# Early Exp table call on ScalarE, and reordered feed-forward quantise and transpose steps on VectorE and TensorE

A Trainium2 kernel in raw Bass, reviewed for correctness before it was run.

## The reference

~~~python
import numpy as np
import jax
import jax.numpy as jnp
def _softmax(x, axis=-1):
    return jax.nn.softmax(x, axis=axis)
def _gelu(x):
    return jax.nn.gelu(x, approximate=True)
def _silu(x):
    return jax.nn.silu(x)
def _sigmoid(x):
    return jax.nn.sigmoid(x)
def _layernorm(x, axis=-1, eps=1e-05):
    m = jnp.mean(x, axis=axis, keepdims=True)
    v = jnp.var(x, axis=axis, keepdims=True)
    return (x - m) / jnp.sqrt(v + eps)
def _scatter_add(tgt, idx, src, axis=0):
    return tgt.at[idx].add(src)
def _segment_sum(src, seg, n):
    return jax.ops.segment_sum(src, seg, n)
kernel_name = 'mk_xattn_ffn_d1_seqx_r4_89c59a'
def setup_inputs(seed: int=0):
    np.random.seed(seed)
    _w = jnp.asarray
    def _rec_inputs():
        import jax
        import jax.numpy as jnp
        _rk = jax.random.key(seed)
        x = 7.22e-05 + 1 * jax.random.normal(jax.random.fold_in(_rk, 1), (8, 256, 512), jnp.float32)
        _lenS = 256 - jax.random.randint(jax.random.fold_in(_rk, 7), (8,), 0, max(1, 256 // 4) + 1, jnp.int32)
        _lenS2 = 256 - jax.random.randint(jax.random.fold_in(_rk, 8), (8,), 0, max(1, 256 // 4) + 1, jnp.int32)
        _ctx_2048P = jax.random.normal(jax.random.fold_in(_rk, 11), (8, 16, 512), jnp.float32)
        _ctx_2048c = jax.random.dirichlet(jax.random.fold_in(_rk, 511), 0.3 * jnp.ones((16,), jnp.float32), (8, 256))
        _ctx_2048t = jnp.einsum('bsk,bkd->bsd', _ctx_2048c, _ctx_2048P)
        _ctx_2048t = _ctx_2048t * jax.lax.rsqrt(jnp.mean(jnp.square(_ctx_2048t)) + 1e-12) * 0.953939
        ctx_2048 = 4.13588e-05 + 0.999923 * (_ctx_2048t + 0.3 * jax.random.normal(jax.random.fold_in(_rk, 611), (8, 256, 512), jnp.float32))
        _validS = jnp.arange(256)[None, :] < _lenS[:, None]
        _validS2 = jnp.arange(256)[None, :] < _lenS2[:, None]
        _causal = jnp.tril(jnp.ones((256, 256), dtype=bool))
        mask_SxS2_bc0 = jnp.logical_not(jnp.broadcast_to(_validS2[0:1, :], (256, 256)))
        mask_BxS2_bk0 = jnp.logical_not(jnp.broadcast_to(_validS2[:, :], (8, 256)))
        return (x, ctx_2048, mask_SxS2_bc0, mask_BxS2_bk0)
    x, ctx_2048, mask_SxS2_bc0, mask_BxS2_bk0 = _rec_inputs()
    def _L0_xattn_setup():
        import jax, jax.numpy as jnp
        import numpy as np
        B, LQ, LKV = (4, 256, 256)
        HID, H, G = (512, 32, 8)
        HD = HID // H
        HPG = H // G
        key = jax.random.key(seed)
        ks = jax.random.split(key, 10)
        s = 0.02
        inp = {'X': jax.random.normal(ks[0], (B, LQ, HID), jnp.float32), 'encoder_output': jax.random.normal(ks[1], (B, LKV, HID), jnp.float32), 'causal_mask': jnp.triu(jnp.ones((LQ, LKV), bool), 1), 'padding_mask': jnp.zeros((B, LKV), bool).at[B // 2:, LKV - LKV // 4:].set(True), 'Wq': jax.random.normal(ks[2], (HID, HID), jnp.float32) * s, 'bq': jnp.zeros((HID,), jnp.float32), 'Wk': jax.random.normal(ks[3], (G * HD, HID), jnp.float32) * s, 'bk': jnp.zeros((G * HD,), jnp.float32), 'Wv': jax.random.normal(ks[4], (G * HD, HID), jnp.float32) * s, 'bv': jnp.zeros((G * HD,), jnp.float32), 'Wo': jax.random.normal(ks[5], (HID, HID), jnp.float32) * s, 'bo': jnp.zeros((HID,), jnp.float32)}
        return inp
    _L0_xattn_all = _L0_xattn_setup()
    _L0_xattn_in = {k: v for k, v in _L0_xattn_all.items() if k in ('Wq', 'bq', 'Wk', 'bk', 'Wv', 'bv', 'Wo', 'bo')}
    del _L0_xattn_all
    def _L0_ffn_setup():
        import jax, jax.numpy as jnp
        import numpy as np
        EPS = 1e-05
        def rms_norm(x):
            return x * jax.lax.rsqrt(jnp.mean(x * x, axis=-1, keepdims=True) + EPS)
        def act_quant(x):
            scale = 127.0 / jnp.clip(jnp.max(jnp.abs(x), axis=-1, keepdims=True), 1e-05)
            q = jnp.clip(jnp.round(x * scale), -128.0, 127.0) / scale
            return x + jax.lax.stop_gradient(q - x)
        def weight_quant(w):
            scale = 1.0 / jnp.clip(jnp.mean(jnp.abs(w)), 1e-05)
            q = jnp.clip(jnp.round(w * scale), -1.0, 1.0) / scale
            return w + jax.lax.stop_gradient(q - w)
        def bitlinear158(x, w, b):
            xq = act_quant(rms_norm(x))
            wq = weight_quant(w)
            return jnp.einsum('bsd,od->bso', xq, wq) + b
        def layer_norm(x, g, b):
            mu = jnp.mean(x, axis=-1, keepdims=True)
            var = jnp.mean((x - mu) ** 2, axis=-1, keepdims=True)
            return (x - mu) * jax.lax.rsqrt(var + EPS) * g + b
        key = jax.random.key(seed)
        ks = jax.random.split(key, 3)
        d, inner = (512, 2048)
        x = jax.random.normal(ks[0], (4, 512, d), dtype=jnp.float32)
        w1 = jax.random.normal(ks[1], (inner, d), dtype=jnp.float32) * 0.02
        b1 = jnp.zeros((inner,), jnp.float32)
        ln_g = jnp.ones((inner,), jnp.float32)
        ln_b = jnp.zeros((inner,), jnp.float32)
        w2 = jax.random.normal(ks[2], (d, inner), dtype=jnp.float32) * 0.02
        b2 = jnp.zeros((d,), jnp.float32)
        return {'x': x, 'w1': w1, 'b1': b1, 'ln_g': ln_g, 'ln_b': ln_b, 'w2': w2, 'b2': b2}
    _L0_ffn_all = _L0_ffn_setup()
    _L0_ffn_in = {k: v for k, v in _L0_ffn_all.items() if k in ('w1', 'b1', 'ln_g', 'ln_b', 'w2', 'b2')}
    del _L0_ffn_all
    return {'x': x, 'ctx_2048': ctx_2048, 'mask_SxS2_bc0': mask_SxS2_bc0, 'mask_BxS2_bk0': mask_BxS2_bk0, 'L0_xattn_Wq': _L0_xattn_in['Wq'], 'L0_xattn_bq': _L0_xattn_in['bq'], 'L0_xattn_Wk': _L0_xattn_in['Wk'], 'L0_xattn_bk': _L0_xattn_in['bk'], 'L0_xattn_Wv': _L0_xattn_in['Wv'], 'L0_xattn_bv': _L0_xattn_in['bv'], 'L0_xattn_Wo': _L0_xattn_in['Wo'], 'L0_xattn_bo': _L0_xattn_in['bo'], 'L0_ffn_w1': _L0_ffn_in['w1'], 'L0_ffn_b1': _L0_ffn_in['b1'], 'L0_ffn_ln_g': _L0_ffn_in['ln_g'], 'L0_ffn_ln_b': _L0_ffn_in['ln_b'], 'L0_ffn_w2': _L0_ffn_in['w2'], 'L0_ffn_b2': _L0_ffn_in['b2']}
def reference(x, ctx_2048, mask_SxS2_bc0, mask_BxS2_bk0, L0_xattn_Wq, L0_xattn_bq, L0_xattn_Wk, L0_xattn_bk, L0_xattn_Wv, L0_xattn_bv, L0_xattn_Wo, L0_xattn_bo, L0_ffn_w1, L0_ffn_b1, L0_ffn_ln_g, L0_ffn_ln_b, L0_ffn_w2, L0_ffn_b2):
    import jax
    import jax.numpy as jnp
    def _L0_xattn_ref(X, encoder_output, causal_mask, padding_mask, Wq, bq, Wk, bk, Wv, bv, Wo, bo):
        import jax, jax.numpy as jnp
        import numpy as np
        B, LQ, LKV = (4, 256, 256)
        HID, H, G = (512, 32, 8)
        HD = HID // H
        HPG = H // G
        b = X.shape[0]
        q = X @ Wq.T + bq
        k = encoder_output @ Wk.T + bk
        v = encoder_output @ Wv.T + bv
        q = q.reshape(b, LQ, G, HPG, HD).transpose(0, 2, 3, 1, 4)
        k = k.reshape(b, LKV, G, HD).transpose(0, 2, 1, 3)
        v = v.reshape(b, LKV, G, HD).transpose(0, 2, 1, 3)
        scores = jnp.einsum('bgrqd,bgkd->bgrqk', q, k) / jnp.sqrt(jnp.float32(HD))
        scores = jnp.where(causal_mask[None, None, None, :, :], -jnp.inf, scores)
        scores = jnp.where(padding_mask[:, None, None, None, :], -jnp.inf, scores)
        w = jax.nn.softmax(scores, axis=-1)
        out = jnp.einsum('bgrqk,bgkd->bgrqd', w, v)
        out = out.reshape(b, H, LQ, HD).transpose(0, 2, 1, 3).reshape(b, LQ, HID)
        return out @ Wo.T + bo
    def _L0_ffn_ref(x, w1, b1, ln_g, ln_b, w2, b2):
        import jax, jax.numpy as jnp
        import numpy as np
        EPS = 1e-05
        def rms_norm(x):
            return x * jax.lax.rsqrt(jnp.mean(x * x, axis=-1, keepdims=True) + EPS)
        def act_quant(x):
            scale = 127.0 / jnp.clip(jnp.max(jnp.abs(x), axis=-1, keepdims=True), 1e-05)
            q = jnp.clip(jnp.round(x * scale), -128.0, 127.0) / scale
            return x + jax.lax.stop_gradient(q - x)
        def weight_quant(w):
            scale = 1.0 / jnp.clip(jnp.mean(jnp.abs(w)), 1e-05)
            q = jnp.clip(jnp.round(w * scale), -1.0, 1.0) / scale
            return w + jax.lax.stop_gradient(q - w)
        def bitlinear158(x, w, b):
            xq = act_quant(rms_norm(x))
            wq = weight_quant(w)
            return jnp.einsum('bsd,od->bso', xq, wq) + b
        def layer_norm(x, g, b):
            mu = jnp.mean(x, axis=-1, keepdims=True)
            var = jnp.mean((x - mu) ** 2, axis=-1, keepdims=True)
            return (x - mu) * jax.lax.rsqrt(var + EPS) * g + b
        h = jax.nn.silu(bitlinear158(x, w1, b1))
        h = jax.nn.gelu(h, approximate=False)
        h = layer_norm(h, ln_g, ln_b)
        return bitlinear158(h, w2, b2)
    x = x + _L0_xattn_ref(_layernorm(x, axis=-1), ctx_2048, mask_SxS2_bc0, mask_BxS2_bk0, L0_xattn_Wq, L0_xattn_bq, L0_xattn_Wk, L0_xattn_bk, L0_xattn_Wv, L0_xattn_bv, L0_xattn_Wo, L0_xattn_bo)
    x = x + _L0_ffn_ref(_layernorm(x, axis=-1), L0_ffn_w1, L0_ffn_b1, L0_ffn_ln_g, L0_ffn_ln_b, L0_ffn_w2, L0_ffn_b2)
    return x
_drawn_inputs = setup_inputs
def setup_inputs(seed=0):
    import zlib
    import numpy as np
    out = dict(_drawn_inputs(seed))
    spreads = {'L0_xattn_bq': (0.0, 0.601),
     'L0_xattn_bk': (0.0, 0.8),
     'L0_xattn_bv': (0.0, 0.1),
     'L0_xattn_bo': (0.0, 0.1),
     'L0_ffn_b1': (0.0, 0.1),
     'L0_ffn_ln_g': (1.0, 0.2),
     'L0_ffn_ln_b': (0.0, 0.1),
     'L0_ffn_b2': (0.0, 0.1)}
    factors = {'L0_xattn_Wq': 3.478, 'L0_xattn_Wk': 3.467}
    for name, (base, spread) in spreads.items():
        noise = np.random.default_rng([zlib.crc32(name.encode()), seed]).standard_normal(out[name].shape)
        drawn = base * np.exp(spread * noise) if base else spread * noise
        out[name] = jnp.asarray(drawn.astype(out[name].dtype))
    for name, factor in factors.items():
        out[name] = (out[name] * factor).astype(out[name].dtype)
    return out
~~~

## The kernel before

This version passed the check below.

Parts that the change does not touch are left out, as marked.

~~~python
from contextlib import ExitStack
import concourse.bass as bass
from concourse import mybir
ALU = mybir.AluOpType
ACT = mybir.ActivationFunctionType
AX = mybir.AxisListType
F32 = mybir.dt.float32
BF16 = mybir.dt.bfloat16
U8 = mybir.dt.uint8
I32 = mybir.dt.int32
P = 128
B, T, D = 8, 256, 512
TT = T // P
H, G, HD = 32, 8, 16
R = H // G
KD = D // P
INNER = 2048
KI = INNER // P
NC = INNER // 512
TERMS = [(0, 0), (0, 1), (0, 2), (1, 0), (1, 1), (2, 0)]
ROWS_SPLIT = len(TERMS) * HD
ROW_MASK = ROWS_SPLIT
ROW_MAX = ROWS_SPLIT + 1
ROWS_1 = ROWS_SPLIT + 1
ROWS_2 = ROWS_SPLIT + 4
BIG = 1e30
MAGIC = 1.5 * 2.0 ** 23
EPS = 1e-5
QMIN = 1e-5
PT_SLOTS = 4
ROW_LOADS = 7
CONSTANTS = {"-1/2": -0.5, "-1": -1.0, "eps": EPS, "127": 127.0, "1": 1.0, "1/inner": 1.0 / INNER,
             "-1/inner": -1.0 / INNER}
def wait_for(eng, sem, value):
    if isinstance(value, int) and value <= 0:
        return
    eng.wait_ge(sem, value)
def build(nc, x, ctxT, mask_q, mask_k, mask_row0, pad, wq, wkv, wo, bq, bk, bv, bo,
          w1, b1, ln_g, ln_b, w2, b2, out):
    with ExitStack() as ctx:
        def sb(name, shape, dt=F32):
            return ctx.enter_context(nc.sbuf_tensor(name, shape, dt))
        def ps(name, shape, dt=F32):
            return ctx.enter_context(nc.psum_tensor(name, shape, dt))
        def sem(name):
            return ctx.enter_context(nc.semaphore(name))
        wq_sb = sb("wq_sb", [P, KD, D])
        wkv_sb = sb("wkv_sb", [P, KD, 2 * P])
        wo_sb = sb("wo_sb", [P, R, D])
        w1t = sb("w1t", [P, KD, INNER], BF16)
        w2t = sb("w2t", [P, KI, D], BF16)
        bq_sb = sb("bq_sb", [P, R])
        bq_scaled = sb("bq_scaled", [P, R])
        bk_sb = sb("bk_sb", [P, 1])
        bv_bc = sb("bv_bc", [P, P])
        bo_bc = sb("bo_bc", [P, D])
        b2_bc = sb("b2_bc", [P, D])
        b1_rows = sb("b1_rows", [P, INNER], BF16)
        g_bc = sb("g_bc", [P, INNER])
        b_bc = sb("b_bc", [P, INNER])
        ident = sb("ident", [P, P])
        identb = sb("identb", [P, P], BF16)
        ones = sb("ones", [P, P])
        mneg_q = sb("mneg_q", [P, TT, T], BF16)
        mneg_k = sb("mneg_k", [P, TT, T], BF16)
        const = sb("const", [P, len(CONSTANTS)])
        wz = sb("wz", [P, 2])
        carrier = sb("carrier", [P, 1])
        wscale = sb("wscale", [P, 2])
        winv = sb("winv", [P, 2])
        flag_f = sb("flag_f", [P, 2])
        flag_i = sb("flag_i", [P, 1], I32)
        x_sb = sb("x_sb", [P, TT, D])
        xb_sb = sb("xb_sb", [P, TT, D])
        ctx_sb = sb("ctx_sb", [P, KD, T])
        xnT = sb("xnT", [P, KD, T])
        qk = sb("qk", [P, R + 1, T])
        part = sb("part", [P, 3, R + 1, T], BF16)
        Q = sb("Q", [P, G, R, T], BF16)
        K = sb("K", [P, G, T], BF16)
        v_sb = sb("v_sb", [P, TT, P])
        vaug = sb("vaug", [P, TT, G, 2 * HD])
        negm = sb("negm", [P, TT, H])
        probe = sb("probe", [P, TT, H])
        mrest = sb("mrest", [P, TT, H])
        mpart = sb("mpart", [P, TT, 3, H], BF16)
        mT = sb("mT", [3 * H, T], BF16)
        PT = sb("PT", [P, PT_SLOTS, R, T])
        o_raw = sb("o_raw", [P, 4, T])
        num = sb("num", [P, 4, T])
        rec = sb("rec", [P, 4, T])
        denc = sb("denc", [P, 2, 32])
        ln1 = sb("ln1", [P, TT, 6])
        mv1 = sb("mv1", [P, TT, 2])
        rs1 = sb("rs1", [P, TT, 2])
        x1 = sb("x1", [P, TT, D])
        x1b = sb("x1b", [P, TT, D])
        hn = rec[:].rearrange("p g t -> p (g t)").rearrange("p (t n) -> p t n", t=TT)
        xq = sb("xq", [P, TT, D], BF16)
        xqT = sb("xqT", [P, KD, T], BF16)
        inv6 = sb("inv6", [P, TT, P], BF16)
# ... lines 102 to 110 left out
        s3 = sb("s3", [P, 8, TT])
        z2 = sb("z2", [P, TT])
        masks_u8 = xqT[:].rearrange("p k t -> p (k t)").bitcast(U8)
        mq_u8 = masks_u8[:, 0:2 * T].rearrange("p (t n) -> p t n", t=TT)
        mk_u8 = masks_u8[:, 2 * T:4 * T].rearrange("p (t n) -> p t n", t=TT)
        m0_u8 = masks_u8[:, 4 * T:5 * T]
        pad_u8 = masks_u8[0:B, 5 * T:6 * T]
        dcol = sb("dcol", [P, 1])
        wsum_c = sb("wsum_c", [P, 2, 16])
        wsum = sb("wsum", [P, 2])
        mdiff = x1b[:, 0, :].rearrange("p (t n) -> p t n", t=TT)
        negf = x1b[0:B, 1, 0:T]
        negk = x1[:, :, :].rearrange("p t n -> p (t n)").bitcast(BF16)[0:B, :].rearrange(
            "p (g n) -> p g n", g=G)
        b1_in = o_raw[:, 0, 0:16]
        b1_rest = o_raw[:, 1, 0:16]
        b1_part = o_raw[:, 2, 0:24].bitcast(BF16).rearrange("p (c n) -> p c n", c=3)
        S0 = ps("S0", [P, R, T])
        S1 = ps("S1", [P, R, T])
        PV = ps("PV", [P, R, T])
        ST = [S0, S1]
        RING_1 = [S0, S1, PV]
        FF = ps("FF", [P, 2, 512])
        PVw = PV[:, :, :].rearrange("p r t -> p (r t)")
        FFw = FF[:, :, :].rearrange("p r t -> p (r t)")
        FFr = FFw.rearrange("p (r t) -> p r t", r=R)
        q_d = nc.dram_tensor("q_d", (3, HD, G, R * T), BF16, kind="Internal").ap()
        k_d = nc.dram_tensor("k_d", (3, HD, G, T), BF16, kind="Internal").ap()
        m_d = nc.dram_tensor("m_d", (3, H * T), BF16, kind="Internal").ap()
        neg_d = nc.dram_tensor("neg_d", (B, G * T), BF16, kind="Internal").ap()
        b1_d = nc.dram_tensor("b1_d", (3, INNER), BF16, kind="Internal").ap()
        o_d = nc.dram_tensor("o_d", (2, P, 4 * T), F32, kind="Internal").ap()
        rec_d = nc.dram_tensor("rec_d", (2, R, 4 * T), F32, kind="Internal").ap()
        names = """w_kv w_q w_bias w_masks w_one w_two w_b1 c_ident c_ones c_identb c_row c_vones c_const
        c_zero k_dif k_dcol k_flagp k_flag k_flag2 k_neg k_negd k_mneg k_flagi k_bq k_b1 k_b1d k_b1r
        w_chunk w_z carried w_sum w_tot w_mean w_inv w_step w1_done w2_done
        x_in ctx_in xr_in xb_made ln1_st ln1_mv ln1_ve ln1_rs xn_made xnT_ps xnT_made
        kv_ps k_made v_made v_placed q_ps q_made p1_made r1_made p2_made p3_made q0_out q1_out q2_out k0_out k1_out k2_out rows_in0 rows_in1
        s1_ps max_made m_a m_b m_c m_d1 m_e m_f mT_ps mT_made m_out m_in
        s2_ps pt_made pv_made o_made o_out num_in den_in denr rec_out rec_in on_made wo_ps x1_made
        ln2_st ln2_mv x1b_made a_1 a_2 a_3 a_4 a_5 a_6 hn_made amax_made b_1 b_2 b_3 b_4 b_5 b_6 b_7 b_8 b_9
        xq_a xqT_ps inv_ps xqT_made inv_made f1_ps silu_made gelu_made mu_made sqd_made
        e_1 e_2 e_3 g_made y_made sq_made hmax_made
        d_1 d_2 d_3 d_4 d_5 d_6 d_7 d_8 hs_made hq_made hqT_ps hqT_made f2_ps
        out_made out_stored""".split()
        S = {n: sem(n) for n in names}
        block = ctx.enter_context(nc.Block())
        def over_batches(eng, body):
            def valid(b):
                return b if 0 <= b < B else None
            for n in range(-1, 3):
                body(valid(n), valid(n + 1), valid(n - 1), valid(n - 2))
            with eng.Fori(3, B - 1) as n:
                body(n, n + 1, n - 1, n - 2)
            for n in range(B - 1, B + 2):
                body(valid(n), valid(n + 1), valid(n - 1), valid(n - 2))
        def at_start(b):
            return isinstance(b, int) and b == 0
        @block.sync
        def _(sp):
            sp.dma_start(x_sb[:], x[0]).then_inc(S["x_in"], 16)
            sp.dma_start(wkv_sb[:], wkv).then_inc(S["w_kv"], 16)
            sp.dma_start(ctx_sb[:], ctxT[0]).then_inc(S["ctx_in"], 16)
            sp.dma_start(wq_sb[:], wq).then_inc(S["w_q"], 16)
            sp.dma_start(bq_sb[:], bq).then_inc(S["w_bias"], 16)
            sp.dma_start(bk_sb[:], bk).then_inc(S["w_bias"], 16)
            sp.dma_start(bv_bc[:], bv.partition_broadcast(P)).then_inc(S["w_bias"], 16)
            sp.dma_start(mq_u8, mask_q).then_inc(S["w_masks"], 16)
            sp.dma_start(mk_u8, mask_k).then_inc(S["w_masks"], 16)
            sp.dma_start(m0_u8, mask_row0.partition_broadcast(P)).then_inc(S["w_masks"], 16)
            sp.dma_start(pad_u8, pad).then_inc(S["w_masks"], 16)
            sp.dma_start(b1_in, b1.rearrange("o (p n) -> (o p) n", p=P)).then_inc(S["w_b1"], 16)
            sp.dma_start(work[:], w1).then_inc(S["w_chunk"], 16)
            def load_attention(a):
# ... lines 185 to 246 left out
            def weights_and_biases():
                for to, of in ((bo_bc, bo), (b2_bc, b2), (g_bc, ln_g), (b_bc, ln_b)):
                    sp.dma_start(to[:], of.partition_broadcast(P)).then_inc(S["w_two"], 16)
                sp.dma_start(wo_sb[:], wo).then_inc(S["w_one"], 16)
                sp.wait_ge(S["k_b1"], 3)
                sp.dma_start(b1_d.rearrange("c (p n) -> p c n", p=P), b1_part).then_inc(S["k_b1d"], 16)
# ... lines 253 to 256 left out
            def body(c, a, f, t):
                if a is not None and not at_start(a):
                    load_attention(a)
                if t is not None and not at_start(t):
                    store(t - 1)
                if c is not None:
# ... lines 263 to 274 left out
                if at_start(a):
                    sp.wait_ge(S["c_row"], 2)
                if a is not None:
                    rows_back(a, 0)
# ... lines 279 to 294 left out
        def _(pool):
            pool.memset(ident[:], 0.0).then_inc(S["c_ident"], 1)
            pool.wait_ge(S["c_ident"], 1)
            pool.affine_select(out=ident[:], in_=ident[:], compare_op=ALU.not_equal, fill=1.0,
                               base=0, pattern=[[-1, P]], channel_multiplier=1).then_inc(S["c_ident"], 1)
            for n, value in enumerate(CONSTANTS.values()):
                pool.memset(const[:, n:n + 1], value).then_inc(S["c_const"], 1)
            def cst(name, shape=(P, TT)):
                n = list(CONSTANTS).index(name)
                c = const[:, n:n + 1]
                return c.broadcast_to(list(shape)) if len(shape) == 2 else c.unsqueeze(2).broadcast_to(list(shape))
            pool.wait_ge(S["c_const"], len(CONSTANTS))
            def tt(out_, in0, in1, op, signal):
                pool.tensor_tensor(out_, in0, in1, op).then_inc(S[signal], 1)
# ... lines 309 to 313 left out
            def residual(c):
                if at_start(c):
                    pool.wait_ge(S["w_two"], 64)
                pool.wait_ge(S["xr_in"], 16 * c + 16)
                tt(xb_sb[:], xb_sb[:], bo_bc[:].unsqueeze(1).broadcast_to([P, TT, D]), ALU.add, "xb_made")
# ... lines 319 to 379 left out
            def norm_3(f):
# ... lines 381 to 385 left out
                tt(st[:, 4, :], st[:, 3, :], cst("-1/2"), ALU.pow, "e_3")
            def scale_2(t):
                pool.wait_ge(S["sq_made"], 2 * t + 2)
                tt(s3[:, 4, :], s3[:, 2, :], cst("1/inner"), ALU.mult, "d_1")
# ... lines 390 to 404 left out
            def body(c, a, f, t):
# ... lines 406 to 409 left out
                if at_start(a):
                    pool.wait_ge(S["ln1_rs"], 1)
                    pool.memset(Q[96:ROWS_2, :, :, :], 1.0).then_inc(S["c_row"], 1)
                    pool.wait_ge(S["c_row"], 1)
                    pool.memset(K[96:ROWS_2, :, :], 1.0).then_inc(S["c_row"], 1)
                    pool.wait_ge(S["c_row"], 2)
                    pool.memset(vaug[:], 1.0).then_inc(S["c_vones"], 1)
                    pool.wait_ge(S["c_vones"], 1)
                    pool.memset(inv6[:], 0.0).then_inc(S["c_zero"], 1)
                    pool.wait_ge(S["c_zero"], 1)
                    pool.memset(b1_rows[:], 0.0).then_inc(S["c_zero"], 1)
                    pool.wait_ge(S["c_zero"], 2)
                if t is not None:
                    residual_2(t)
                    scale_2(t)
                if f is not None:
                    norm_2(f)
# ... lines 427 to 435 left out
        def _(pe):
            def mask_flag():
                pe.wait_ge(S["c_ones"], 1)
                pe.wait_ge(S["k_dcol"], 1)
                pe.matmul(PV[:, 0, 0:1], ones[:], dcol[:], start=True, stop=True).then_inc(S["k_flagp"], 1)
# ... lines 441 to 444 left out
            def project_kv(a):
                if at_start(a):
                    pe.wait_ge(S["w_kv"], 16)
                pe.wait_ge(S["ctx_in"], 16 * a + 16)
                wait_for(pe, S["silu_made"], 8 * (a - 2))
                wait_for(pe, S["out_made"], 2 * (a - 3))
                if isinstance(a, int) and a in (1, 2):
                    pe.wait_ge(S["w_mean"], 3 * a)
                for k in range(KD):
# ... lines 454 to 461 left out
            def turn_x(a):
                if at_start(a):
                    pe.wait_ge(S["c_ident"], 2)
                pe.wait_ge(S["xn_made"], 2 * a + 2)
                pe.wait_ge(S["k_made"], a + 1)
# ... lines 467 to 472 left out
            def project_q(a):
                if at_start(a):
                    pe.wait_ge(S["w_q"], 16)
                pe.wait_ge(S["xnT_made"], a + 1)
                for r in range(R):
# ... lines 478 to 481 left out
            def scores_1(a, n, masked):
# ... lines 483 to 494 left out
                for r in range(R):
                    if masked and r % 2 == 0:
                        pe.matmul(to[:, r:r + 2, :], identb[:],
                                  mneg_q[:, t, :].unsqueeze(1).broadcast_to([P, 2, T]),
# ... lines 499 to 537 left out
            def project_out(f, t, c):
                if at_start(f):
                    pe.wait_ge(S["w_one"], 16)
                if t == 0:
                    pe.wait_ge(S["on_made"], f + 1)
# ... lines 543 to 549 left out
            def turn_xq(f, a):
                if at_start(f):
                    pe.wait_ge(S["c_identb"], 1)
                pe.wait_ge(S["xq_a"], 3 * f + 3)
                if a is not None:
# ... lines 555 to 569 left out
            def layer_1(f, n, t_batch):
# ... lines 571 to 585 left out
                pe.matmul(FF[:, n % 2, :], inv6T[:, t * P:(t + 1) * P], b1_rows[:, cols],
                          start=False, stop=True).then_inc(S["f1_ps"], 1)
            def turn_hq(t, n, f):
                tok, half = n // 2, n % 2
                pe.wait_ge(S["hq_made"], 2 * t + tok + 1)
# ... lines 591 to 601 left out
                                        hq[:, tok, (8 * half + k) * P:(8 * half + k + 1) * P], identb[:])
                last.then_inc(S["hqT_ps"], 1)
            def layer_2(t, n, f):
                tok, quarter = n // 4, n % 4
                if at_start(t) and n == 0:
                    pe.wait_ge(S["w2_done"], 1)
                if quarter == 0:
                    pe.wait_ge(S["hqT_made"], 4 * t + 4)
                    if f is not None:
                        pe.wait_ge(S["silu_made"], 8 * f + 7 + tok)
                for k in range(quarter * KI // 4, (quarter + 1) * KI // 4):
                    last = pe.matmul(FF[:, tok, :], hqT[:, k, tok * P:(tok + 1) * P], w2t[:, k, :],
                                     start=(k == 0), stop=(k == KI - 1))
                if quarter == 3:
                    last.then_inc(S["f2_ps"], 1)
            def body_of(c, a, f, t, masked):
                if f is not None:
                    project_out(f, 0, c)
                if c is not None:
                    turn_max(c)
                if a is not None:
                    project_kv(a)
                if f is not None:
                    project_out(f, 1, c)
                if a is not None:
                    turn_x(a)
                    project_q(a)
                for g in range(G):
                    if c is not None:
                        scores_2(c, 2 * g, masked)
                        scores_2(c, 2 * g + 1, masked)
                        if g > 0:
                            values(c, g - 1)
                    if f is not None and g == 5:
                        turn_xq(f, a)
                    if t is not None and g >= 6:
                        turn_hq(t, 2 * (g - 6), f)
                        turn_hq(t, 2 * (g - 6) + 1, f)
                if c is not None:
                    values(c, G - 1)
                if at_start(c):
                    weight_sum(1)
                for n in range(16):
                    if a is not None:
                        scores_1(a, n, masked)
                    if f is not None and n < 8:
                        layer_1(f, n, t)
                    if t is not None and n >= 8:
                        layer_2(t, n - 8, f)
            def first_body():
                project_kv(0)
                turn_x(0)
                project_q(0)
                mask_flag()
                pe.wait_ge(S["k_flagi"], 1)
                general = pe.value_load(flag_i[0:1, 0:1], min_val=0, max_val=1)
                pe.wait_ge(S["c_identb"], 1)
                pe.wait_ge(S["q_made"], 4)
                weight_sum(0)
                with pe.If(general):
                    for n in range(16):
                        scores_1(0, n, True)
                with pe.Else():
                    for n in range(16):
                        scores_1(0, n, False)
                return general
            general = []
            def body(c, a, f, t):
                if at_start(a):
                    general.append(first_body())
                elif c is None and a is None:
                    body_of(c, a, f, t, False)
                else:
                    with pe.If(general[0]):
                        body_of(c, a, f, t, True)
                    with pe.Else():
                        body_of(c, a, f, t, False)
            over_batches(pe, body)
        @block.scalar
        def _(act):
            def turned_x(a):
                act.wait_ge(S["xnT_ps"], a + 1)
                act.copy(xnT[:].rearrange("p k t -> p (k t)"), FFw).then_inc(S["xnT_made"], 1)
            def queries(a):
                act.wait_ge(S["q_ps"], a + 1)
                if at_start(a):
                    act.wait_ge(S["k_bq"], 1)
                wait_for(act, S["p3_made"], a)
                for r in range(R):
                    act.activation(qk[:, r, :], FFr[:, r, :], ACT.Identity, bias=bq_scaled[:, r:r + 1],
                                   scale=0.25).then_inc(S["q_made"], 1)
            def exps(c, n):
                act.wait_ge(S["s2_ps"], 16 * c + n + 1)
                wait_for(act, S["pv_made"], 8 * c + (n - PT_SLOTS) // TT + 1)
                act.activation(PT[:, n % PT_SLOTS, :, :], ST[n % 2][:], ACT.Exp).then_inc(S["pt_made"], 1)
            def values_out(c):
                act.wait_ge(S["pv_made"], 8 * c + 8)
                act.wait_ge(S["o_out"], 16 * (2 * c + 1))
                act.copy(o_raw[:].rearrange("p g t -> p (g t)"), PVw).then_inc(S["o_made"], 1)
            def silu(f, n):
                t, c = n // NC, n % NC
                act.wait_ge(S["f1_ps"], 8 * f + n + 1)
                if n == 0:
                    act.wait_ge(S["b_4"], f + 1)
                    if at_start(f):
                        act.wait_ge(S["w2_done"], 1)
                    else:
                        act.wait_ge(S["hq_made"], 2 * f)
                act.activation(h[:, t, c * 512:(c + 1) * 512], FF[:, n % 2, :], ACT.Silu,
                               scale=s2[:, 7, t:t + 1]).then_inc(S["silu_made"], 1)
            def gelu(f, t):
                act.wait_ge(S["silu_made"], 8 * f + 4 * t + 4)
                if t == 0:
                    wait_for(act, S["e_3"], f)
                act.activation(h[:, t, :], h[:, t, :], ACT.Gelu, accum_out=st[:, 0, t:t + 1]
                               ).then_inc(S["gelu_made"], 1)
            def deviations(f, t):
                act.wait_ge(S["mu_made"], 2 * f + t + 1)
                wait_for(act, S["hqT_ps"], 4 * f)
                act.activation(hq[:, t, :], h[:, t, :], ACT.Square, bias=st[:, 1, t:t + 1],
                               accum_out=st[:, 2, t:t + 1]).then_inc(S["sqd_made"], 1)
            def squares(t, tok):
                act.wait_ge(S["y_made"], 2 * t + tok + 1)
                if tok == 0:
                    wait_for(act, S["d_1"], 2 * t)
                act.activation(hq[:, tok, :], h[:, tok, :], ACT.Square, accum_out=s3[:, 2, tok:tok + 1]
                               ).then_inc(S["sq_made"], 1)
            def body(c, a, f, t):
                if t is not None:
                    squares(t, 0)
                if a is not None:
                    turned_x(a)
                if t is not None:
                    squares(t, 1)
                for n in range(16):
                    if c is not None:
                        exps(c, n)
                    if a is not None and n == 0:
                        queries(a)
                if c is not None:
                    values_out(c)
                if f is not None:
                    for n in range(8):
                        silu(f, n)
                    gelu(f, 0)
                    gelu(f, 1)
                    deviations(f, 0)
                    deviations(f, 1)
            over_batches(act, body)
        @block.vector
        def _(dve):
            dve.memset(ones[:], 1.0).then_inc(S["c_ones"], 1)
            def masks():
                dve.wait_ge(S["w_masks"], 64)
                dve.tensor_tensor(mdiff, mq_u8, m0_u8.unsqueeze(1).broadcast_to([P, TT, T]),
                                  ALU.not_equal).then_inc(S["k_dif"], 1)
                dve.wait_ge(S["k_dif"], 1)
                dve.tensor_reduce(dcol[:], mdiff, AX.XY, ALU.max).then_inc(S["k_dcol"], 1)
                dve.tensor_scalar(mneg_q[:], mq_u8, -BIG, None, ALU.mult).then_inc(S["k_mneg"], 1)
                dve.tensor_scalar(mneg_k[:], mk_u8, -BIG, None, ALU.mult).then_inc(S["k_mneg"], 1)
                dve.wait_ge(S["c_ident"], 2)
                dve.tensor_copy(identb[:], ident[:]).then_inc(S["c_identb"], 1)
                dve.wait_ge(S["w_b1"], 16)
                dve.tensor_copy(b1_part[:, 0, :], b1_in).then_inc(S["k_b1"], 1)
                dve.wait_ge(S["k_b1"], 1)
                dve.tensor_tensor(b1_rest, b1_in, b1_part[:, 0, :], ALU.subtract).then_inc(S["k_dif"], 1)
                dve.wait_ge(S["k_dif"], 2)
                dve.tensor_copy(b1_part[:, 1, :], b1_rest).then_inc(S["k_b1"], 1)
                dve.wait_ge(S["k_b1"], 2)
                dve.tensor_tensor(b1_part[:, 2, :], b1_rest, b1_part[:, 1, :], ALU.subtract
                                  ).then_inc(S["k_b1"], 1)
            def key_masks():
                dve.wait_ge(S["k_flagp"], 1)
                dve.tensor_scalar(flag_f[:, 0:1], PV[:, 0, 0:1], 0.5, None, ALU.is_gt).then_inc(S["k_flag"], 1)
                dve.wait_ge(S["k_flag"], 1)
                dve.tensor_scalar(flag_f[:, 1:2], flag_f[:, 0:1], -1.0, 1.0, ALU.mult, ALU.add
                                  ).then_inc(S["k_flag"], 1)
                dve.wait_ge(S["k_flag"], 2)
                dve.scalar_tensor_tensor(out=negf, in0=m0_u8[0:B, :], scalar=flag_f[0:B, 1:2], in1=pad_u8,
                                         op0=ALU.mult, op1=ALU.add).then_inc(S["k_flag2"], 1)
                dve.wait_ge(S["k_flag2"], 1)
                dve.tensor_scalar(negk, negf.unsqueeze(1).broadcast_to([B, G, T]), -BIG, None, ALU.mult
                                  ).then_inc(S["k_neg"], 1)
                dve.tensor_copy(flag_i[:], flag_f[:, 0:1]).then_inc(S["k_flagi"], 1)
            def weight_abs_sum(n):
                dve.wait_ge(S["w_chunk"], 16 * n + 16)
# ... lines 788 to 822 left out
            def keys_and_values(a):
                dve.wait_ge(S["kv_ps"], a + 1)
                if at_start(a):
                    dve.wait_ge(S["w_bias"], 48)
                dve.tensor_scalar(qk[:, R, :], FFw[:, 0:T], bk_sb[:, 0:1], None, ALU.add
                                  ).then_inc(S["k_made"], 1)
# ... lines 829 to 833 left out
            def values_placed(a):
                dve.wait_ge(S["v_made"], a + 1)
                if at_start(a):
                    dve.wait_ge(S["c_vones"], 1)
                wait_for(dve, S["pv_made"], 8 * a)
                dve.tensor_scalar(vaug[:, :, :, 0:HD], v_sb[:].rearrange("p t (g d) -> p t g d", g=G),
# ... lines 840 to 896 left out
            def norm_2_apply(f):
# ... lines 898 to 906 left out
                dve.tensor_scalar(s2[:, 5, :], s2[:, 4, :], QMIN, None, ALU.max).then_inc(S["b_1"], 1)
            def quantise_1(f):
                dve.wait_ge(S["b_3"], f + 1)
                for t in range(TT):
                    dve.tensor_scalar(hn[:, t, :], hn[:, t, :], s2[:, 6, t:t + 1], MAGIC,
                                      ALU.mult, ALU.add).then_inc(S["xq_a"], 1)
                dve.wait_ge(S["xq_a"], 3 * f + 2)
                wait_for(dve, S["xqT_ps"], f)
                dve.tensor_scalar(xq[:], hn, MAGIC, None, ALU.subtract).then_inc(S["xq_a"], 1)
            def turn_1(f):
                dve.wait_ge(S["xqT_ps"], f + 1)
                wait_for(dve, S["f1_ps"], 8 * f)
                dve.tensor_scalar(xqT[:].rearrange("p k t -> p (k t)"), FF[:, 0, :].bitcast(BF16),
                                  127.0, -128.0, ALU.min, ALU.max).then_inc(S["xqT_made"], 1)
                dve.wait_ge(S["inv_ps"], f + 1)
                dve.tensor_copy(inv6T[:], FF[:, 1, 0:T // 2].bitcast(BF16)).then_inc(S["inv_made"], 1)
            def gain(t, tok):
                dve.wait_ge(S["sqd_made"], 2 * t + tok + 1)
                dve.scalar_tensor_tensor(out=h[:, tok, :], in0=h[:, tok, :], scalar=st[:, 1, tok:tok + 1],
                                         in1=g_bc[:], op0=ALU.add, op1=ALU.mult).then_inc(S["g_made"], 1)
            def shift(t, tok):
                dve.wait_ge(S["e_3"], t + 1)
                dve.wait_ge(S["g_made"], 2 * t + tok + 1)
                dve.scalar_tensor_tensor(out=h[:, tok, :], in0=h[:, tok, :], scalar=st[:, 4, tok:tok + 1],
                                         in1=b_bc[:], op0=ALU.mult, op1=ALU.add).then_inc(S["y_made"], 1)
            def maximum_2(t, tok):
                dve.wait_ge(S["y_made"], 2 * t + tok + 1)
                if tok == 0:
                    wait_for(dve, S["d_3"], t)
                dve.tensor_reduce(s3[:, 3, tok:tok + 1], h[:, tok, :], AX.X, ALU.max,
                                  apply_absolute_value=True).then_inc(S["hmax_made"], 1)
            def clip_2(t):
                dve.wait_ge(S["d_3"], t + 1)
                dve.tensor_scalar(s3[:, 6, :], s3[:, 6, :], QMIN, None, ALU.max).then_inc(S["d_4"], 1)
            def quantise_2(t):
                dve.wait_ge(S["d_7"], t + 1)
                for tok in range(TT):
                    dve.tensor_scalar(h[:, tok, :], h[:, tok, :], s3[:, 1, tok:tok + 1], MAGIC,
                                      ALU.mult, ALU.add).then_inc(S["hs_made"], 1)
                for tok in range(TT):
                    dve.wait_ge(S["hs_made"], 2 * t + tok + 1)
                    dve.tensor_scalar(hq[:, tok, :], h[:, tok, :], MAGIC, None, ALU.subtract
                                      ).then_inc(S["hq_made"], 1)
            def turn_2(t, n):
                tok, half = n // 2, n % 2
                dve.wait_ge(S["hqT_ps"], 4 * t + n + 1)
                wait_for(dve, S["f2_ps"], 2 * t)
                dve.tensor_scalar(hqT[:, 8 * half:8 * half + 8, tok * P:(tok + 1) * P],
                                  FF[:, n % 2, :].bitcast(BF16).rearrange("p (k t) -> p k t", k=8),
                                  127.0, -128.0, ALU.min, ALU.max).then_inc(S["hqT_made"], 1)
            def residual_2(t, tok):
                if tok == 0:
                    dve.wait_ge(S["d_8"], t + 1)
                    dve.wait_ge(S["x1b_made"], t + 1)
                dve.wait_ge(S["f2_ps"], 2 * t + tok + 1)
                dve.scalar_tensor_tensor(out=x1b[:, tok, :], in0=FF[:, tok, :], scalar=z2[:, tok:tok + 1],
                                         in1=x1b[:, tok, :], op0=ALU.mult, op1=ALU.add
                                         ).then_inc(S["out_made"], 1)
            def body(c, a, f, t):
                if c is not None:
                    no_key(c)
                if a is not None:
                    norm_1(a)
                if t is not None:
                    gain(t, 0)
                if c is not None:
                    max_rows(c)
                if a is not None:
                    norm_1_apply(a)
                if at_start(a):
                    dve.wait_ge(S["w_bias"], 48)
                    dve.tensor_scalar(bq_scaled[:], bq_sb[:], 0.25, None, ALU.mult).then_inc(S["k_bq"], 1)
                if t is not None:
                    shift(t, 0)
                if a is not None:
                    keys_and_values(a)
                    values_in(a)
                if at_start(a):
                    masks()
                if at_start(c):
                    quantise_weight(0, w1t[:].rearrange("p k n -> p (k n)"), "w1_done")
                if f is not None:
                    residual_1(f, 0)
                if t is not None:
                    gain(t, 1)
                if f is not None:
                    residual_1(f, 1)
                if t is not None:
                    shift(t, 1)
                    maximum_2(t, 0)
                    maximum_2(t, 1)
                if f is not None:
                    norm_2(f)
                if at_start(f):
                    quantise_weight(1, w2t[:].rearrange("p k n -> p (k n)"), "w2_done")
                if a is not None:
                    split(a)
                if t is not None:
                    clip_2(t)
                if f is not None:
                    norm_2_apply(f)
                if t is not None:
                    quantise_2(t)
                if f is not None:
                    quantise_1(f)
                if at_start(c):
                    weight_abs_sum(1)
                if c is not None:
                    first_values_out(c)
                if f is not None:
                    turn_1(f)
                if t is not None:
                    for n in range(4):
                        turn_2(t, n)
                if at_start(a):
                    key_masks()
                    weight_abs_sum(0)
                    weight_scale(0)
                if at_start(c):
                    weight_scale(1)
                for n in range(16):
                    if a is not None:
                        maximum(a, n)
                    if a is not None and n == 1:
                        values_placed(a)
                    if t is not None and n in (11, 15):
                        residual_2(t, (n - 11) // 4)
                    if c is not None and n == 6:
                        reciprocal(c)
                    if c is not None and n == 12:
                        divide(c)
            over_batches(dve, body)
_INPUTS = ["x", "ctxT", "mask_q", "mask_k", "mask_row0", "pad", "wq", "wkv", "wo", "bq", "bk", "bv", "bo",
           "w1", "b1", "ln_g", "ln_b", "w2", "b2"]
def _layouts(x, ctx_2048, mask_SxS2_bc0, mask_BxS2_bk0, L0_xattn_Wq, L0_xattn_bq, L0_xattn_Wk,
             L0_xattn_bk, L0_xattn_Wv, L0_xattn_bv, L0_xattn_Wo, L0_xattn_bo, L0_ffn_w1, L0_ffn_b1,
             L0_ffn_ln_g, L0_ffn_ln_b, L0_ffn_w2, L0_ffn_b2):
    import numpy as np
    mask = np.asarray(mask_SxS2_bc0)
    wk, wv = np.asarray(L0_xattn_Wk), np.asarray(L0_xattn_Wv)
    return {
        "x": np.asarray(x).reshape(B, TT, P, D).transpose(0, 2, 1, 3),
        "ctxT": np.asarray(ctx_2048).transpose(0, 2, 1).reshape(B, KD, P, T).transpose(0, 2, 1, 3),
# ... lines 1050 to 1067 left out
def kernel(**inputs):
# ... lines 1069 to 1074 left out
    for name in _INPUTS:
        a = np.ascontiguousarray(laid[name])
        arrays[f"in_{name}"] = a
        args[name] = nc.dram_tensor(f"in_{name}", a.shape, mybir.dt.from_np(a.dtype), kind="ExternalInput").ap()
    args["out"] = nc.dram_tensor("out_0", (B, P, TT, D), F32, kind="ExternalOutput").ap()
# ... lines 1080 to 1084 left out
~~~

## The change

The change aims to take waits off the critical path of the batch pipeline. ScalarE issues a one-column `ACT.Exp` before the sixteen `exps`, so the switch to the exponential table is paid while TensorE still prepares the first score tile. On VectorE `clip_2` moves ahead of `split`, `quantise_2` is divided into `scale_2` and `round_2`, and `first_values_out` goes between them so that PV is released sooner. On TensorE `turn_xq` and `turn_hq` move to later groups, so the attention groups do not wait for the quantised rows.

~~~diff
--- before.py
+++ after.py
@@ -64,8 +64,9 @@
         mneg_q = sb("mneg_q", [P, TT, T], BF16)
         mneg_k = sb("mneg_k", [P, TT, T], BF16)
         const = sb("const", [P, len(CONSTANTS)])
         wz = sb("wz", [P, 2])
+        table_call = sb("table_call", [P, 1])
         carrier = sb("carrier", [P, 1])
         wscale = sb("wscale", [P, 2])
         winv = sb("winv", [P, 2])
         flag_f = sb("flag_f", [P, 2])
@@ -140,9 +141,9 @@
         neg_d = nc.dram_tensor("neg_d", (B, G * T), BF16, kind="Internal").ap()
         b1_d = nc.dram_tensor("b1_d", (3, INNER), BF16, kind="Internal").ap()
         o_d = nc.dram_tensor("o_d", (2, P, 4 * T), F32, kind="Internal").ap()
         rec_d = nc.dram_tensor("rec_d", (2, R, 4 * T), F32, kind="Internal").ap()
-        names = """w_kv w_q w_bias w_masks w_one w_two w_b1 c_ident c_ones c_identb c_row c_vones c_const
+        names = """w_kv w_q w_bias w_masks w_one w_two w_b1 c_ident c_table c_ones c_identb c_row c_vones c_const
         c_zero k_dif k_dcol k_flagp k_flag k_flag2 k_neg k_negd k_mneg k_flagi k_bq k_b1 k_b1d k_b1r
         w_chunk w_z carried w_sum w_tot w_mean w_inv w_step w1_done w2_done
         x_in ctx_in xr_in xb_made ln1_st ln1_mv ln1_ve ln1_rs xn_made xnT_ps xnT_made
         kv_ps k_made v_made v_placed q_ps q_made p1_made r1_made p2_made p3_made q0_out q1_out q2_out k0_out k1_out k2_out rows_in0 rows_in1
@@ -631,15 +632,18 @@
                         scores_2(c, 2 * g, masked)
                         scores_2(c, 2 * g + 1, masked)
                         if g > 0:
                             values(c, g - 1)
-                    if f is not None and g == 5:
+                    if f is not None and g == 6:
                         turn_xq(f, a)
-                    if t is not None and g >= 6:
-                        turn_hq(t, 2 * (g - 6), f)
-                        turn_hq(t, 2 * (g - 6) + 1, f)
+                    if t is not None and g == 7:
+                        turn_hq(t, 0, f)
+                        turn_hq(t, 1, f)
                 if c is not None:
                     values(c, G - 1)
+                if t is not None:
+                    turn_hq(t, 2, f)
+                    turn_hq(t, 3, f)
                 if at_start(c):
                     weight_sum(1)
                 for n in range(16):
                     if a is not None:
@@ -678,8 +682,9 @@
                         body_of(c, a, f, t, False)
             over_batches(pe, body)
         @block.scalar
         def _(act):
+            act.wait_ge(S["c_table"], 1)
             def turned_x(a):
                 act.wait_ge(S["xnT_ps"], a + 1)
                 act.copy(xnT[:].rearrange("p k t -> p (k t)"), FFw).then_inc(S["xnT_made"], 1)
             def queries(a):
@@ -732,8 +737,10 @@
                 if a is not None:
                     turned_x(a)
                 if t is not None:
                     squares(t, 1)
+                if c is not None:
+                    act.activation(table_call[:], table_call[:], ACT.Exp)
                 for n in range(16):
                     if c is not None:
                         exps(c, n)
                     if a is not None and n == 0:
@@ -750,8 +757,9 @@
             over_batches(act, body)
         @block.vector
         def _(dve):
             dve.memset(ones[:], 1.0).then_inc(S["c_ones"], 1)
+            dve.memset(table_call[:], 0.0).then_inc(S["c_table"], 1)
             def masks():
                 dve.wait_ge(S["w_masks"], 64)
                 dve.tensor_tensor(mdiff, mq_u8, m0_u8.unsqueeze(1).broadcast_to([P, TT, T]),
                                   ALU.not_equal).then_inc(S["k_dif"], 1)
@@ -937,13 +945,14 @@
                                   apply_absolute_value=True).then_inc(S["hmax_made"], 1)
             def clip_2(t):
                 dve.wait_ge(S["d_3"], t + 1)
                 dve.tensor_scalar(s3[:, 6, :], s3[:, 6, :], QMIN, None, ALU.max).then_inc(S["d_4"], 1)
-            def quantise_2(t):
+            def scale_2(t):
                 dve.wait_ge(S["d_7"], t + 1)
                 for tok in range(TT):
                     dve.tensor_scalar(h[:, tok, :], h[:, tok, :], s3[:, 1, tok:tok + 1], MAGIC,
                                       ALU.mult, ALU.add).then_inc(S["hs_made"], 1)
+            def round_2(t):
                 for tok in range(TT):
                     dve.wait_ge(S["hs_made"], 2 * t + tok + 1)
                     dve.tensor_scalar(hq[:, tok, :], h[:, tok, :], MAGIC, None, ALU.subtract
                                       ).then_inc(S["hq_made"], 1)
@@ -998,22 +1007,24 @@
                 if f is not None:
                     norm_2(f)
                 if at_start(f):
                     quantise_weight(1, w2t[:].rearrange("p k n -> p (k n)"), "w2_done")
+                if t is not None:
+                    clip_2(t)
                 if a is not None:
                     split(a)
-                if t is not None:
-                    clip_2(t)
                 if f is not None:
                     norm_2_apply(f)
                 if t is not None:
-                    quantise_2(t)
+                    scale_2(t)
+                if at_start(c):
+                    weight_abs_sum(1)
+                if c is not None:
+                    first_values_out(c)
+                if t is not None:
+                    round_2(t)
                 if f is not None:
                     quantise_1(f)
-                if at_start(c):
-                    weight_abs_sum(1)
-                if c is not None:
-                    first_values_out(c)
                 if f is not None:
                     turn_1(f)
                 if t is not None:
                     for n in range(4):
~~~

## The check

The check is the build for the chip, then a run in the instruction-level simulator with its race detector on. The run must end, and the outputs must be finite and agree with the reference within bounds. The ways it can end:

A. it passes
B. a data race: two accesses to the same memory (SBUF, PSUM or DRAM) that nothing orders, a PSUM bank conflict among them
C. a semaphore race: a wait that different increments can meet, or an increment or clear that is not ordered with a wait and can change what the wait sees
D. deadlock or hang: instructions wait on each other for ever, whether the build finds the cycle, the simulator stops, or the run times out
E. NaN or inf turns up in an output or on the way
F. wrong values: finite, but they differ from the reference by more than the check allows
G. a read of memory that was never written or still holds another tile's data, or an access out of bounds
H. the build refuses the kernel: no space, an operand or instruction that the hardware rules do not allow, or a check of the builder such as low-precision accumulation
I. the chip stops the program with an error

## The review, before the run

**The table call (least trusted).** `table_call` is set once, by `dve.memset(table_call[:], 0.0).then_inc(S["c_table"], 1)`. ScalarE waits once with `act.wait_ge(S["c_table"], 1)`. Every trip with a `c` then runs `act.activation(table_call[:], table_call[:], ACT.Exp)`. Input and output are the same column, and nothing resets it.

`over_batches` gives `c` the values 0 to 7, so the column passes through exp eight times:
- c=0: exp(0) = 1
- c=1: 2.718
- c=2: 15.15
- c=3: about 3.81e6
- c=4: exp(3.81e6), where fp32 overflows above about 88.7, so inf
- c=5 to 7: inf again, since the Trainium skill's ScalarE page gives +Inf → +Inf for exp.

No output reads `table_call`, so the results stay right. An instruction nevertheless writes inf from the fifth batch on. Elsewhere the masks use a finite `BIG = 1e30`, and the quantise scales are clipped with `QMIN`. If the simulator checks each instruction's result for finiteness, the run stops at c=4.

**Order on `table_call`.** The memset is ordered by `c_table`, with one increment against one wait. Successive calls carry no increment. Each is followed in order by `exps(c, n)`, which increments `pt_made`. `values_out(c)` then waits for `pv_made` 8c+8, which follows those exps through TensorE. So call c is complete before call c+1 reads, provided ScalarE completes in order. A race is unlikely.

**VectorE, `scale_2` and `round_2`.** `scale_2` still waits for `d_7` and increments `hs_made` twice per batch. `round_2` waits for `hs_made` 2t+tok+1 and increments `hq_made` twice. The counts are unchanged. `silu` still waits for `hq_made` 2f before it overwrites `h`. The name `scale_2` also exists on the Pool side, in a separate function scope.

**`first_values_out` earlier.** It still follows `residual_1(f, 0)` and `residual_1(f, 1)`, so the reads by `project_out(f)` are behind it. `hn` aliases `rec`. `reciprocal(c)`, from which the new `rec` data derives, still comes at n == 6 in the later loop, after `quantise_1(f)` has consumed `hn`. No ordering on that alias is lost.

**Deadlock, TensorE.** `first_values_out` should need only the first four groups, which end at g == 4, before `turn_xq` at g == 6. VectorE then does `round_2`, `quantise_1`, `turn_1` and the four `turn_2`. TensorE offers `turn_xq`, `turn_hq` 0 and 1, the last `values`, then `turn_hq` 2 and 3, in matching order. The moved `turn_hq` calls still precede `layer_1` and `layer_2`. When `c` or `f` is None in the last trips, the guards remain consistent.

**Deadlock, `clip_2` before `split`.** `clip_2` waits for `d_3` from Pool. That needs `sq_made`, which ScalarE raises in `squares` before `exps` and `queries`, and `hmax_made`, which VectorE raised earlier. Neither needs `split(a)`. The residual risk is in omitted Pool and SP lines, should something ahead of Pool's `scale_2` need the split rows.

**PSUM banks.** `turn_xq` and `turn_hq` keep their relative order on FF. `turn_xq` only moves later than the queries' reads.

**Space.** The visible buffers, with plausible sizes for the omitted ones, come to roughly 211 KB per partition. The Trainium skill's SBUF page gives about 208 KiB (212,992 bytes) usable. One more four-byte column should fit, though not by much.

**Numerics.** The quantise arithmetic is the same instructions in another order, so wrong values are unlikely.

Chances: A 20%, B 5%, C 2%, D 6%, E 61%, F 2%, G 1%, H 2%, I 1%.

Forecast: E.

## The result

The version produced NaN or inf.

~~~text
NonfiniteError: dt.float32@table_call_set:[[1, 128], [1, 1]]_acted has 128 nonfinite elements, 100%
~~~

## The repair

A later version passed the same check. Against the failing version:

~~~diff
--- before.py
+++ after.py
@@ -59,19 +59,19 @@
         g_bc = sb("g_bc", [P, INNER])
         b_bc = sb("b_bc", [P, INNER])
         ident = sb("ident", [P, P])
         identb = sb("identb", [P, P], BF16)
         ones = sb("ones", [P, P])
         mneg_q = sb("mneg_q", [P, TT, T], BF16)
         mneg_k = sb("mneg_k", [P, TT, T], BF16)
         const = sb("const", [P, len(CONSTANTS)])
         wz = sb("wz", [P, 2])
-        table_call = sb("table_call", [P, 1])
+        table_call = sb("table_call", [P, 2])
         carrier = sb("carrier", [P, 1])
         wscale = sb("wscale", [P, 2])
         winv = sb("winv", [P, 2])
         flag_f = sb("flag_f", [P, 2])
         flag_i = sb("flag_i", [P, 1], I32)
         x_sb = sb("x_sb", [P, TT, D])
         xb_sb = sb("xb_sb", [P, TT, D])
         ctx_sb = sb("ctx_sb", [P, KD, T])
         xnT = sb("xnT", [P, KD, T])
@@ -733,19 +733,19 @@
                                ).then_inc(S["sq_made"], 1)
             def body(c, a, f, t):
                 if t is not None:
                     squares(t, 0)
                 if a is not None:
                     turned_x(a)
                 if t is not None:
                     squares(t, 1)
                 if c is not None:
-                    act.activation(table_call[:], table_call[:], ACT.Exp)
+                    act.activation(table_call[:, 1:2], table_call[:, 0:1], ACT.Exp)
                 for n in range(16):
                     if c is not None:
                         exps(c, n)
                     if a is not None and n == 0:
                         queries(a)
                 if c is not None:
                     values_out(c)
                 if f is not None:
                     for n in range(8):
@@ -1010,22 +1010,22 @@
                     quantise_weight(1, w2t[:].rearrange("p k n -> p (k n)"), "w2_done")
                 if t is not None:
                     clip_2(t)
                 if a is not None:
                     split(a)
                 if f is not None:
                     norm_2_apply(f)
                 if t is not None:
                     scale_2(t)
+                if c is not None:
+                    first_values_out(c)
                 if at_start(c):
                     weight_abs_sum(1)
-                if c is not None:
-                    first_values_out(c)
                 if t is not None:
                     round_2(t)
                 if f is not None:
                     quantise_1(f)
                 if f is not None:
                     turn_1(f)
                 if t is not None:
                     for n in range(4):
                         turn_2(t, n)
~~~

## Which parts matter

Each of these was run through the same check:

- only the part of the repair at lines 68 to 68 (from `table_call = sb("table_call", [P, 1])`) of the failing version: produced NaN or inf, as before
- only the part of the repair at lines 742 to 742 (from `act.activation(table_call[:], table_call[:], ACT.Exp)`) of the failing version: was refused by the build ("IndexError: slice (Some(1), Some(2), None) for dimension 1 is out of range [0, 1] for [128, 1] /   line 684, in build: @block.scalar /   line 757, in _: over_batches(act, body)")
- only the part of the repair at lines 1019 to 1022 (from `if at_start(c):`) of the failing version: produced NaN or inf, as before
- the repair without its part at lines 68 to 68 (from `table_call = sb("table_call", [P, 1])`) of the failing version: was refused by the build ("IndexError: slice (Some(1), Some(2), None) for dimension 1 is out of range [0, 1] for [128, 1] /   line 684, in build: @block.scalar /   line 757, in _: over_batches(act, body)")
- the repair without its part at lines 742 to 742 (from `act.activation(table_call[:], table_call[:], ACT.Exp)`) of the failing version: produced NaN or inf, as before
- the repair without its part at lines 1019 to 1022 (from `if at_start(c):`) of the failing version: passed the check

## Why

The fault is one line on ScalarE: `act.activation(table_call[:], table_call[:], ACT.Exp)`. Its input and its output are the same [P, 1] column. The line stands in `body` under `if c is not None:`, so it runs once for every batch.

The only other write to the buffer is `dve.memset(table_call[:], 0.0).then_inc(S["c_table"], 1)`. It stands at the head of the VectorE block, outside `body`, so it runs once. Each call after the first therefore takes the previous call's result as its input.

`over_batches` gives `c` the values 0 to 7. Counted from the memset, the results are:

- c=0: exp(0) = 1
- c=1: exp(1) = about 2.718
- c=2: exp(2.718) = about 15.15
- c=3: exp(15.15) = about 3.81e6
- c=4: exp(3.81e6), which is past fp32's limit of about 88.7 for the input, so inf

The call only exists to bring in the Exp table early, and no other instruction uses its value. The simulator nevertheless checks what the instruction wrote. The message `NonfiniteError: dt.float32@table_call_set:[[1, 128], [1, 1]]_acted has 128 nonfinite elements, 100%` names this buffer. All 128 partitions started from the same 0.0, so all overflow in the same call.

Two lines of the repair remove the fault, and they work only together. `table_call = sb("table_call", [P, 2])` gives the buffer a second column. `act.activation(table_call[:, 1:2], table_call[:, 0:1], ACT.Exp)` reads column 0 and writes column 1. The memset over `table_call[:]` now zeroes both columns and nothing writes column 0 again, so every call computes exp(0) = 1.

The runs agree. The wider buffer alone produced NaN or inf as before. The new call alone was refused by the build, because column `1:2` does not exist in a [128, 1] buffer. The repair without the new call produced NaN or inf as before.

This is a cure and not a silencing of the check. The feedback from output to input is gone, and the table call still runs at the same place.

The third part, which puts `first_values_out(c)` before `weight_abs_sum(1)`, has nothing to do with the fault. Alone it still produced NaN or inf, and the repair without it passed. That last run also shows that the reordering on VectorE and TensorE in the original change passes the check as it stood.

The message names no trip. That the overflow falls at c=4 comes from the arithmetic alone. Whether the early call saves any time is not shown.

## On a chip

The fault would most likely do no harm on a chip: the diff shows every use of `table_call`, and no other instruction reads it, so the inf would stay in that column. The Trainium skill's page "ScalarE: Activation LUTs" has exp turn +Inf into +Inf and gives one cost per element for every function tried, so later calls would run as before. This rests on the code and that page; no chip run is shown.

## The review in hindsight

The review was right, and the step that decided it was following the column's value through the trips instead of stopping at the fact that nothing reads it. It noted "Input and output are the same column, and nothing resets it", counted `c` from 0 to 7, and placed the first inf at c=4.

It left one condition open, "If the simulator checks each instruction's result for finiteness", and the message shows that the result of this activation was checked.

Its clearing of the VectorE and TensorE reordering is borne out by the run of the repair without the part at lines 1019 to 1022, which passed. Its argument for the order of successive calls, "provided ScalarE completes in order", was a supposition. The passing versions also keep repeated writes to one column with no increment on the call itself, and the race detector raised nothing there; they no longer read what an earlier call wrote.

## What to carry to other kernels

When a dummy instruction is added for its side effect, such as a table load, work out its value over every trip of the loop, even if nothing reads the result. An instruction that writes its own input on every trip, with nothing resetting that input between trips, is a recurrence, and exp starting from 0 overflows fp32 on its fifth application. Give it an input that is never overwritten and a separate output, because the simulator checks what a ScalarE activation writes whether or not it reaches an output.
